# A change to a kernel

A Trainium2 kernel in Tile. Each change is traced through the code before it is run; then its result is given, and at the end why.

## The inputs

From the reference program:

~~~python
kernel_name = 'mk_seq_preln_d1_jaxref_r8_6f34af'
~~~

The reference program's inputs, by name, type and shape:

~~~text
L0_attn_x: float32 [4, 512, 256]
L0_attn_W_in: float32 [256, 256]
L0_attn_b_in: float32 [256]
L0_attn_W_gx: float32 [8, 32, 16]
L0_attn_b_gx: float32 [8, 16]
L0_attn_W_ga: float32 [8, 32, 16]
L0_attn_b_ga: float32 [8, 16]
L0_attn_a_real: float32 [128]
L0_attn_a_imag: float32 [128]
L0_attn_W_out: float32 [256, 256]
L0_attn_b_out: float32 [256]
L0_ffn_gate_w: float32 [32, 256]
L0_ffn_w11: float32 [32, 128, 256]
L0_ffn_w33: float32 [32, 128, 256]
L0_ffn_w22: float32 [32, 256, 128]
L0_ffn_sw1: float32 [256, 256]
L0_ffn_sw2: float32 [256, 256]
L0_ffn_sw3: float32 [256, 256]
~~~

## The kernel

This version passes the check below.

~~~python
import math
from contextlib import ExitStack
import concourse.bass as bass
import concourse.tile as tile
from concourse import mybir
from concourse.masks import make_identity
from concourse._compat import with_exitstack
F32 = mybir.dt.float32
AF = mybir.ActivationFunctionType
ALU = mybir.AluOpType
AX = mybir.AxisListType
PSUM = bass.MemoryType.PSUM
DRAM = bass.MemoryType.DRAM
P = 128
B, T, D = 4, 512, 256
KC = D // P
E, INTER = 32, 128
NSH = 2
G, TOPK_G, TOPK = 8, 4, 6
EPG = E // G
ROUTE_SCALE = 2.5
NT = T // P
EC = 4
CH = 32
NCH = T // CH
LN_EPS = 1e-5
TWO_PI = 2.0 * math.pi
MAGIC = 1.5 * 2.0**23
C_BIN, C_BGX, C_BGA, C_AR, C_AI, C_BOUT, NVEC = 0, 2, 3, 4, 5, 6, 8
@with_exitstack
def kernel_body(ctx, tc, x, w_in, w_gx, w_ga, vecs, w_out, gate, w11, w33, w22, sw1, sw3, sw2, out):
    nc = tc.nc
    V, A, PE, GP, SP = nc.vector, nc.scalar, nc.tensor, nc.gpsimd, nc.sync
    const = ctx.enter_context(tc.tile_pool(name="const", bufs=1))
    wts = ctx.enter_context(tc.tile_pool(name="wts", bufs=1))
    tmp = ctx.enter_context(tc.tile_pool(name="tmp", bufs=1))
    act2 = ctx.enter_context(tc.tile_pool(name="act2", bufs=2))
    ffn = ctx.enter_context(tc.tile_pool(name="ffn", bufs=2))
    small = ctx.enter_context(tc.tile_pool(name="small", bufs=2))
    dram = ctx.enter_context(tc.tile_pool(name="dram", bufs=2, space=DRAM))
    ps_a = ctx.enter_context(tc.tile_pool(name="ps_a", bufs=2, space=PSUM))
    ps_gu = ctx.enter_context(tc.tile_pool(name="ps_gu", bufs=2, space=PSUM))
    ps_y = ctx.enter_context(tc.tile_pool(name="ps_y", bufs=1, space=PSUM))
    def load_x(b):
        t = act2.tile([P, KC, T], F32, tag="x", name=f"x_{b}")
        SP.dma_start(out=t, in_=x[:, b])
        return t
    xs = {0: load_x(0)}
    vec = const.tile([P, NVEC], F32, name="vec")
    SP.dma_start(out=vec, in_=vecs)
    win_sb = const.tile([P, KC, D], F32, name="win_sb")
    SP.dma_start(out=win_sb, in_=w_in.rearrange("(k p) m -> p k m", p=P))
    nh, hi, hj = w_gx.shape
    hpk = nh // KC
    gws = []
    for name, w in (("wgx_sb", w_gx), ("wga_sb", w_ga)):
        t = const.tile([P, KC, hpk * hj], F32, name=name)
        GP.memset(t, 0.0)
        wv = w.rearrange("(k h) i j -> h i k j", k=KC)
        for h in range(hpk):
            SP.dma_start(out=t[h * hi : (h + 1) * hi, :, h * hj : (h + 1) * hj], in_=wv[h])
        gws.append(t)
    wgx_sb, wga_sb = gws
    wout_sb = const.tile([P, KC, D], F32, name="wout_sb")
    SP.dma_start(out=wout_sb, in_=w_out.rearrange("(k p) m -> p k m", p=P))
    gate_sb = const.tile([P, KC, E], F32, name="gate_sb")
    SP.dma_start(out=gate_sb, in_=gate)
    experts = []
    def load_experts(n, srcs, name):
        t1 = wts.tile([P, n, KC, INTER], F32, name=f"w1_{name}")
        t3 = wts.tile([P, n, KC, INTER], F32, name=f"w3_{name}")
        t2 = wts.tile([P, n, D], F32, name=f"w2_{name}")
        for t, s in zip((t1, t3, t2), srcs):
            SP.dma_start(out=t, in_=s)
        for i in range(n):
            experts.append((t1[:, i], t3[:, i], t2[:, i]))
    load_experts(NSH, (sw1, sw3, sw2), "sh")
    xs[1] = load_x(1)
    for c in range(E // EC):
        cut = slice(c * EC, (c + 1) * EC)
        load_experts(EC, (w11[:, cut], w33[:, cut], w22[:, cut]), f"e{c}")
    ident = const.tile([P, P], F32, name="ident")
    make_identity(nc, ident)
    ones = const.tile([P, P], F32, name="ones")
    V.memset(ones, 1.0 / D)
    eps = const.tile([P, 1], F32, name="eps")
    V.memset(eps, LN_EPS)
    keep = const.tile([P, T], F32, name="keep")
    V.memset(keep, 1.0)
    V.memset(keep.rearrange("p (c s) -> p c s", s=CH)[:, :, 0:1], 0.0)
    grp = const.tile([P, NT, G + 8 - TOPK_G], F32, name="grp")
    V.memset(grp, -1.0)
    cand = const.tile([P, NT, E + 8 - TOPK], F32, name="cand")
    V.memset(cand, -3.0)
    aim = const.tile([P, 1], F32, name="aim")
    V.tensor_scalar(aim, vec[:, C_AI : C_AI + 1], 1.0 / TWO_PI, None, ALU.mult)
    ar = vec[:, C_AR : C_AR + 1]
    sp_u = const.tile([P, 1], F32, name="sp_u")
    V.scalar_tensor_tensor(sp_u, ar, -1.0, ar, ALU.mult, ALU.max)
    A.activation(sp_u, sp_u, AF.Exp, scale=-1.0)
    sp_s = const.tile([P, 1], F32, name="sp_s")
    V.tensor_scalar(sp_s, sp_u, 2.0, None, ALU.add)
    V.reciprocal(sp_s, sp_s)
    V.tensor_mul(sp_s, sp_s, sp_u)
    sp_q = const.tile([P, 1], F32, name="sp_q")
    V.tensor_mul(sp_q, sp_s, sp_s)
    sp_p = const.tile([P, 1], F32, name="sp_p")
    V.memset(sp_p, 1.0 / 17.0)
    for n in (15, 13, 11, 9, 7, 5, 3, 1):
        V.tensor_scalar(sp_p, sp_p, sp_q, 1.0 / n, ALU.mult, ALU.add)
    V.tensor_mul(sp_p, sp_p, sp_s)
    sp_m = const.tile([P, 1], F32, name="sp_m")
    V.tensor_scalar(sp_m, ar, 0.0, None, ALU.max)
    V.scalar_tensor_tensor(sp_m, sp_p, 2.0, sp_m, ALU.mult, ALU.add)
    hlog = const.tile([P, 1], F32, name="hlog")
    V.tensor_scalar(hlog, sp_m, -4.0, None, ALU.mult)
    def layernorm(dst, src, b, which):
        mean = ps_a.tile([P, T], F32, tag="a", name=f"mean{which}_{b}")
        for k in range(KC):
            PE.matmul(mean, ones, src[:, k], start=(k == 0), stop=(k == KC - 1))
        for k in range(KC):
            V.tensor_tensor(dst[:, k], src[:, k], mean, ALU.subtract)
        sq = tmp.tile([P, KC, T], F32, tag="sq", name=f"sq{which}_{b}")
        A.activation(sq, dst, AF.Square)
        var = ps_a.tile([P, T], F32, tag="a", name=f"var{which}_{b}")
        for k in range(KC):
            PE.matmul(var, ones, sq[:, k], start=(k == 0), stop=(k == KC - 1))
        rstd = sq[:, 0]
        A.activation(rstd, var, AF.Sqrt, bias=eps)
        V.reciprocal(rstd, rstd)
        for k in range(KC):
            V.tensor_mul(dst[:, k], dst[:, k], rstd)
    def attention(b):
        def t512(tag):
            return tmp.tile([P, T], F32, tag=tag, name=f"{tag}_{b}")
        def fraction(dst, src, k):
            V.tensor_scalar(k, src, MAGIC, MAGIC, ALU.add, ALU.subtract)
            V.tensor_sub(dst, src, k)
        def sincos(s, c, turns):
            A.activation(c, turns, AF.Sin, scale=math.pi)
            A.activation(s, turns, AF.Sin, scale=TWO_PI)
            A.activation(c, c, AF.Square)
            V.tensor_scalar(c, c, -2.0, 1.0, ALU.mult, ALU.add)
        xb = xs[b]
        xn = tmp.tile([P, KC, T], F32, tag="xn", name=f"xn_{b}")
        layernorm(xn, xb, b, 1)
        xh = tmp.tile([P, KC, T], F32, tag="xh", name=f"xh_{b}")
        for m in range(KC):
            ph = ps_a.tile([P, T], F32, tag="a", name=f"ph_{b}_{m}")
            for k in range(KC):
                PE.matmul(ph, win_sb[:, k, m * P : (m + 1) * P], xn[:, k], start=(k == 0), stop=(k == KC - 1))
            A.activation(xh[:, m], ph, AF.Identity, bias=vec[:, C_BIN + m : C_BIN + m + 1])
        gx, ga = t512("gx"), t512("ga")
        for g, w, col in ((ga, wga_sb, C_BGA), (gx, wgx_sb, C_BGX)):
            pg = ps_a.tile([P, T], F32, tag="a", name=f"pg_{b}_{col}")
            half = w.shape[2]
            for k in range(KC):
                PE.matmul(pg[k * half : (k + 1) * half], w[:, k], xh[:, k], start=True, stop=True)
            A.activation(g, pg, AF.Sigmoid, bias=vec[:, col : col + 1])
        th, kk, s, c = t512("th"), t512("kk"), t512("s"), t512("c")
        V.tensor_scalar(th, ga, aim, None, ALU.mult)
        fraction(th, th, kk)
        ph = t512("ph")
        V.tensor_tensor_scan(ph, keep, th, 0.0, ALU.mult, ALU.add)
        phc = ph.rearrange("p (c s) -> p c s", s=CH)
        ck = small.tile([P, NCH], F32, tag="ck", name=f"ck_{b}")
        cs = small.tile([P, NCH], F32, tag="cs", name=f"cs_{b}")
        co = small.tile([P, NCH + 1], F32, tag="co", name=f"co_{b}")
        V.tensor_copy(cs, phc[:, :, CH - 1])
        fraction(cs, cs, ck)
        V.memset(co[:, 0:1], 0.0)
        V.tensor_tensor_scan(co[:, 1:], keep[:, 1 : NCH + 1], cs, 0.0, ALU.mult, ALU.add)
        V.tensor_tensor(phc, phc, co[:, :NCH].unsqueeze(2).to_broadcast([P, NCH, CH]), ALU.add)
        fraction(ph, ph, kk)
        sincos(s, c, th)
        sphi, cphi = t512("sphi"), t512("cphi")
        sincos(sphi, cphi, ph)
        u, r = kk, th
        A.activation(u, ga, AF.Tanh, scale=hlog)
        V.tensor_scalar(r, u, -1.0, 1.0, ALU.mult, ALU.add)
        V.reciprocal(r, r)
        V.scalar_tensor_tensor(u, u, 2.0, r, ALU.mult, ALU.mult)
        mag = t512("mag")
        V.tensor_scalar(mag, u, 1.0, None, ALU.add)
        V.scalar_tensor_tensor(u, u, 2.0, u, ALU.add, ALU.mult)
        V.scalar_tensor_tensor(r, u, 1.0, s, ALU.add, ALU.mult)
        V.tensor_mul(s, r, s)
        zr, zi = t512("zr"), t512("zi")
        V.scalar_tensor_tensor(zr, s, 2.0, u, ALU.mult, ALU.subtract)
        V.scalar_tensor_tensor(zi, r, -2.0, c, ALU.mult, ALU.mult)
        A.activation(s, zr, AF.Square)
        A.activation(c, zi, AF.Square)
        V.scalar_tensor_tensor(s, s, 1e-30, c, ALU.max, ALU.add)
        A.activation(s, s, AF.Sqrt)
        V.tensor_add(s, s, zr)
        wr, wi = zr, zi
        A.activation(wr, s, AF.Sqrt, scale=0.5)
        V.reciprocal(r, wr)
        V.scalar_tensor_tensor(wi, zi, 0.5, r, ALU.mult, ALU.mult)
        V.tensor_mul(wr, wr, gx)
        V.tensor_mul(wi, wi, gx)
        V.tensor_mul(r, wr, cphi)
        V.tensor_mul(u, wi, sphi)
        V.tensor_add(r, r, u)
        V.tensor_mul(wi, wi, cphi)
        V.tensor_mul(wr, wr, sphi)
        V.tensor_sub(wi, wi, wr)
        wr = r
        xr, xi = xh[:, 0], xh[:, 1]
        yr, yi = s, c
        V.tensor_mul(yr, wr, xr)
        V.tensor_mul(u, wi, xi)
        V.tensor_sub(yr, yr, u)
        V.tensor_mul(yi, wr, xi)
        V.tensor_mul(u, wi, xr)
        V.tensor_add(yi, yi, u)
        gr, gi = zr, zi
        V.tensor_tensor_scan(gr, mag, yr, 0.0, ALU.mult, ALU.add)
        V.tensor_tensor_scan(gi, mag, yi, 0.0, ALU.mult, ALU.add)
        h = tmp.tile([P, KC, T], F32, tag="xn", name=f"h_{b}")
        V.tensor_mul(h[:, 0], gr, cphi)
        V.tensor_mul(u, gi, sphi)
        V.tensor_sub(h[:, 0], h[:, 0], u)
        V.tensor_mul(h[:, 1], gr, sphi)
        V.tensor_mul(u, gi, cphi)
        V.tensor_add(h[:, 1], h[:, 1], u)
        x1 = act2.tile([P, KC, T], F32, tag="x1", name=f"x1_{b}")
        for m in range(KC):
            po = ps_a.tile([P, T], F32, tag="a", name=f"po_{b}_{m}")
            for k in range(KC):
                PE.matmul(po, wout_sb[:, k, m * P : (m + 1) * P], h[:, k], start=(k == 0), stop=(k == KC - 1))
            V.scalar_tensor_tensor(x1[:, m], po, vec[:, C_BOUT + m : C_BOUT + m + 1], xb[:, m], ALU.add, ALU.add)
        xn2 = act2.tile([P, KC, T], F32, tag="xn2", name=f"xn2_{b}")
        layernorm(xn2, x1, b, 2)
        return x1, xn2
    def route(b, xn2):
        def sm(tag, *shape):
            return small.tile([P, *shape], F32, tag=tag, name=f"{tag}_{b}")
        pl = ps_a.tile([P, NT, E], F32, tag="a", name=f"pl_{b}")
        for t in range(NT):
            for k in range(KC):
                PE.matmul(pl[:, t], xn2[:, k, t * P : (t + 1) * P], gate_sb[:, k], start=(k == 0), stop=(k == KC - 1))
        sc = sm("sc", NT, E)
        A.activation(sc, pl, AF.Sigmoid)
        V.tensor_reduce(grp[:, :, :G], sc.rearrange("p t (g e) -> p t g e", e=EPG), AX.X, ALU.max)
        top = sm("top", NT, 8)
        for t in range(NT):
            V.max(out=top[:, t], in_=grp[:, t])
        V.memset(top[:, :, TOPK_G:], -1.0)
        grep = sm("grep", NT, G + 8 - TOPK_G)
        for t in range(NT):
            V.match_replace(out=grep[:, t], in_to_replace=top[:, t], in_values=grp[:, t], imm_value=-2.0)
        gsel = sm("gsel", NT, G)
        V.tensor_scalar(gsel, grep[:, :, :G], -2.0, None, ALU.is_equal)
        gout = sm("gout", NT, G)
        V.tensor_scalar(gout, gsel, -1.0, None, ALU.add)
        def per_expert(v):
            return v.rearrange("p t g -> p (t g)").unsqueeze(2).to_broadcast([P, NT * G, EPG])
        w = sm("w", NT, E)
        wg = w.rearrange("p t (g e) -> p (t g) e", e=EPG)
        V.tensor_tensor(wg, sc.rearrange("p t (g e) -> p (t g) e", e=EPG), per_expert(gsel), ALU.mult)
        V.tensor_tensor(wg, wg, per_expert(gout), ALU.add)
        V.tensor_copy(cand[:, :, :E], w)
        top2 = sm("top2", NT, 8)
        for t in range(NT):
            V.max(out=top2[:, t], in_=cand[:, t])
        V.memset(top2[:, :, TOPK:], -3.0)
        crep = sm("crep", NT, E + 8 - TOPK)
        for t in range(NT):
            V.match_replace(out=crep[:, t], in_to_replace=top2[:, t], in_values=cand[:, t], imm_value=-2.0)
        V.scalar_tensor_tensor(w, crep[:, :, :E], -2.0, sc, ALU.is_equal, ALU.mult)
        den = sm("den", NT)
        V.tensor_reduce(den, w, AX.X, ALU.add)
        V.reciprocal(den, den)
        V.tensor_scalar(den, den, ROUTE_SCALE, None, ALU.mult)
        V.tensor_tensor(w, w, den.unsqueeze(2).to_broadcast([P, NT, E]), ALU.mult)
        pt = ps_a.tile([P, T], F32, tag="a", name=f"pt_{b}")
        for t in range(NT):
            PE.transpose(pt[:E, t * P : (t + 1) * P], w[:, t], ident)
        wT = small.tile([E, T], F32, tag="wT", name=f"wT_{b}")
        A.copy(wT, pt[:E])
        wd = dram.tile([E, T], F32, tag="wd", name=f"wd_{b}")
        SP.dma_start(out=wd, in_=wT)
        return wd
    def moe(b, x1, xn2, wd):
        n = NSH + E
        y = [ps_y.tile([P, T], F32, tag=f"y{m}", name=f"y_{b}_{m}") for m in range(KC)]
        bc = {}
        def down(i, a):
            for m in range(KC):
                PE.matmul(y[m], experts[i][2][:, m * P : (m + 1) * P], a, start=(i == 0), stop=(i == n - 1))
        before = None
        for i in range(n):
            w1, w3, _ = experts[i]
            e = i - NSH
            if e >= 0 and e % EC == 0:
                bc[e // EC] = ffn.tile([P, EC, T], F32, tag="bc", name=f"bc_{b}_{e}")
                SP.dma_start(out=bc[e // EC], in_=wd[e : e + EC].partition_broadcast(P))
            g = ps_gu.tile([P, T], F32, tag="g", name=f"g_{b}_{i}")
            v = ps_gu.tile([P, T], F32, tag="v", name=f"v_{b}_{i}")
            for dst, w in ((g, w1), (v, w3)):
                for k in range(KC):
                    PE.matmul(dst, w[:, k], xn2[:, k], start=(k == 0), stop=(k == KC - 1))
            if before is not None:
                down(*before)
            s = ffn.tile([P, T], F32, tag="silu", name=f"silu_{b}_{i}", bufs=3)
            A.activation(s, g, AF.Silu)
            if e >= 0:
                GP.tensor_tensor(s, s, bc[e // EC][:, e % EC], ALU.mult)
            a = ffn.tile([P, T], F32, tag="act", name=f"act_{b}_{i}")
            V.tensor_tensor(a, v, s, ALU.mult)
            before = (i, a)
        down(*before)
        for m in range(KC):
            o = ffn.tile([P, T], F32, tag="silu", name=f"o_{b}_{m}", bufs=3)
            V.tensor_tensor(o, y[m], x1[:, m], ALU.add)
            SP.dma_start(out=out[:, b, m], in_=o)
    ready = {}
    def front(b):
        x1, xn2 = attention(b)
        ready[b] = (x1, xn2, route(b, xn2))
    front(0)
    for b in range(B):
        if b + 1 < B:
            if b + 1 not in xs:
                xs[b + 1] = load_x(b + 1)
            front(b + 1)
        moe(b, *ready.pop(b))
def kernel(**inputs):
    import numpy as np
    import concourse.bacc as bacc
    from concourse.bass_utils import run_bass_kernel_spmd
    def get(name):
        return np.asarray(inputs[name])
    def attn(name):
        return get("L0_attn_" + name)
    def up(w):
        return w.reshape(-1, INTER, KC, P).transpose(3, 0, 2, 1)
    cols = [attn("b_in").reshape(2, P), attn("b_gx").reshape(1, P), attn("b_ga").reshape(1, P),
            attn("a_real").reshape(1, P), attn("a_imag").reshape(1, P), attn("b_out").reshape(2, P)]
    args = {
        "x": attn("x").reshape(B, T, KC, P).transpose(3, 0, 2, 1),
        "w_in": attn("W_in"),
        "w_gx": attn("W_gx"),
        "w_ga": attn("W_ga"),
        "vecs": np.concatenate(cols, 0).T,
        "w_out": attn("W_out"),
        "gate": get("L0_ffn_gate_w").reshape(E, KC, P).transpose(2, 1, 0),
        "w11": up(get("L0_ffn_w11")),
        "w33": up(get("L0_ffn_w33")),
        "w22": get("L0_ffn_w22").transpose(2, 0, 1),
        "sw1": up(get("L0_ffn_sw1")),
        "sw3": up(get("L0_ffn_sw3")),
        "sw2": get("L0_ffn_sw2").reshape(D, NSH, INTER).transpose(2, 1, 0),
    }
    nc = bacc.Bacc("TRN2", target_bir_lowering=False, num_devices=1)
    arrays, aps = {}, []
    for name, a in args.items():
        a = np.ascontiguousarray(a)
        arrays[f"in_{name}_dram"] = a
        aps.append(nc.dram_tensor(f"in_{name}_dram", a.shape, mybir.dt.from_np(a.dtype), kind="ExternalInput").ap())
    aps.append(nc.dram_tensor("out_dram", (P, B, KC, T), F32, kind="ExternalOutput").ap())
    with tile.TileContext(nc) as tc:
        kernel_body(tc, *aps)
    r = run_bass_kernel_spmd(nc, [arrays], core_ids=[0])
    got = r.results[0]["out_dram"]
    return np.ascontiguousarray(got.transpose(1, 3, 2, 0)).reshape(B, T, D)
~~~

## The check

Each version is built for the chip and then run in the instruction-level simulator with its race detector on. The run must end, and the outputs must be finite and agree with the reference within bounds. A version can fail by a data race, a semaphore race, a deadlock, NaN or inf, wrong values, a read of memory that it has not written, or a refusal by the build. The simulator fills memory that was never written with NaN and refuses most reads of bytes that still belong to an earlier tile. Tile gives a tile its slot at its first write; tiles of one tag take their slots in the order in which the code first writes them, while other ready work may be reordered; a deadlock over slots is found when the kernel is built.

## Change 1, to the kernel above

~~~diff
--- before.py
+++ after.py
@@ -6,11 +6,14 @@
 from concourse.masks import make_identity
 from concourse._compat import with_exitstack
 F32 = mybir.dt.float32
+I32 = mybir.dt.int32
 AF = mybir.ActivationFunctionType
 ALU = mybir.AluOpType
 AX = mybir.AxisListType
+ET = mybir.EngineType
 PSUM = bass.MemoryType.PSUM
 DRAM = bass.MemoryType.DRAM
+SYNC_DEP = mybir.DependencyInfo(mybir.DependencyClass.Sync, mybir.DependencyReason.DATA)
 P = 128
 B, T, D = 4, 512, 256
 KC = D // P
@@ -27,6 +30,15 @@
 TWO_PI = 2.0 * math.pi
 MAGIC = 1.5 * 2.0**23
 C_BIN, C_BGX, C_BGA, C_AR, C_AI, C_BOUT, NVEC = 0, 2, 3, 4, 5, 6, 8
+BPG = 4
+NG = B // BPG
+CAP = BPG * T
+ROWS = E * CAP
+NTILE = (TOPK * CAP - E) // P + E
+NTILE += NTILE % 2
+W_COL, D_COL, ROW = D, D + E, D + 2 * E
+NPART = TOPK + 1
+FAR = 1048576.0
 @with_exitstack
 def kernel_body(ctx, tc, x, w_in, w_gx, w_ga, vecs, w_out, gate, w11, w33, w22, sw1, sw3, sw2, out):
     nc = tc.nc
@@ -36,18 +48,20 @@
     tmp = ctx.enter_context(tc.tile_pool(name="tmp", bufs=1))
     act2 = ctx.enter_context(tc.tile_pool(name="act2", bufs=2))
     ffn = ctx.enter_context(tc.tile_pool(name="ffn", bufs=2))
-    small = ctx.enter_context(tc.tile_pool(name="small", bufs=2))
-    dram = ctx.enter_context(tc.tile_pool(name="dram", bufs=2, space=DRAM))
+    small = ctx.enter_context(tc.tile_pool(name="small", bufs=1))
+    dram = ctx.enter_context(tc.tile_pool(name="dram", bufs=1, space=DRAM))
     ps_a = ctx.enter_context(tc.tile_pool(name="ps_a", bufs=2, space=PSUM))
-    ps_gu = ctx.enter_context(tc.tile_pool(name="ps_gu", bufs=2, space=PSUM))
-    ps_y = ctx.enter_context(tc.tile_pool(name="ps_y", bufs=1, space=PSUM))
+    ps_m = ctx.enter_context(tc.tile_pool(name="ps_m", bufs=1, space=PSUM))
     def load_x(b):
-        t = act2.tile([P, KC, T], F32, tag="x", name=f"x_{b}")
+        t = tmp.tile([P, KC, T], F32, tag="x", name=f"x_{b}")
         SP.dma_start(out=t, in_=x[:, b])
         return t
     xs = {0: load_x(0)}
     vec = const.tile([P, NVEC], F32, name="vec")
     SP.dma_start(out=vec, in_=vecs)
+    bout = const.tile([1, D], F32, name="bout")
+    SP.dma_start(out=bout.rearrange("o (c p) -> o c p", p=P), in_=vecs[:, C_BOUT:].rearrange("(o p) c -> o c p", o=1),
+                 allow_slow_non_contiguous=True)
     win_sb = const.tile([P, KC, D], F32, name="win_sb")
     SP.dma_start(out=win_sb, in_=w_in.rearrange("(k p) m -> p k m", p=P))
     nh, hi, hj = w_gx.shape
@@ -65,33 +79,60 @@
     SP.dma_start(out=wout_sb, in_=w_out.rearrange("(k p) m -> p k m", p=P))
     gate_sb = const.tile([P, KC, E], F32, name="gate_sb")
     SP.dma_start(out=gate_sb, in_=gate)
-    experts = []
-    def load_experts(n, srcs, name):
-        t1 = wts.tile([P, n, KC, INTER], F32, name=f"w1_{name}")
-        t3 = wts.tile([P, n, KC, INTER], F32, name=f"w3_{name}")
-        t2 = wts.tile([P, n, D], F32, name=f"w2_{name}")
-        for t, s in zip((t1, t3, t2), srcs):
-            SP.dma_start(out=t, in_=s)
-        for i in range(n):
-            experts.append((t1[:, i], t3[:, i], t2[:, i]))
-    load_experts(NSH, (sw1, sw3, sw2), "sh")
-    xs[1] = load_x(1)
-    for c in range(E // EC):
-        cut = slice(c * EC, (c + 1) * EC)
-        load_experts(EC, (w11[:, cut], w33[:, cut], w22[:, cut]), f"e{c}")
+    s1 = wts.tile([P, NSH, KC, INTER], F32, name="s1")
+    s3 = wts.tile([P, NSH, KC, INTER], F32, name="s3")
+    s2 = wts.tile([P, NSH, D], F32, name="s2")
+    for t, s in ((s1, sw1), (s3, sw3), (s2, sw2)):
+        SP.dma_start(out=t, in_=s)
     ident = const.tile([P, P], F32, name="ident")
     make_identity(nc, ident)
     ones = const.tile([P, P], F32, name="ones")
-    V.memset(ones, 1.0 / D)
+    V.memset(ones, 1.0)
     eps = const.tile([P, 1], F32, name="eps")
     V.memset(eps, LN_EPS)
     keep = const.tile([P, T], F32, name="keep")
     V.memset(keep, 1.0)
     V.memset(keep.rearrange("p (c s) -> p c s", s=CH)[:, :, 0:1], 0.0)
+    before = const.tile([P, P], F32, name="before")
+    GP.affine_select(out=before, in_=ones, pattern=[[1, P]], compare_op=ALU.is_gt, fill=0.0, base=0, channel_multiplier=-1)
+    part = const.tile([P, 1], F32, name="part")
+    GP.iota(part, pattern=[[0, 1]], base=0, channel_multiplier=1, allow_small_or_imprecise_dtypes=True)
+    enum = const.tile([P, E], F32, name="enum")
+    GP.iota(enum, pattern=[[1, E]], base=0, channel_multiplier=0, allow_small_or_imprecise_dtypes=True)
+    left = const.tile([P, NT, E], F32, name="left")
+    GP.iota(left, pattern=[[0, NT], [-CAP, E]], base=ROWS, channel_multiplier=0, allow_small_or_imprecise_dtypes=True)
     grp = const.tile([P, NT, G + 8 - TOPK_G], F32, name="grp")
     V.memset(grp, -1.0)
     cand = const.tile([P, NT, E + 8 - TOPK], F32, name="cand")
     V.memset(cand, -3.0)
+    xg = [dram.tile([ROWS, ROW], F32, name=f"xg_{g}") for g in range(NG)]
+    zz = [dram.tile([NPART * CAP, D], F32, name=f"zz_{g}") for g in range(NG)]
+    blank = const.tile([P, ROW], F32, name="blank")
+    V.memset(blank, 0.0)
+    V.memset(blank[:, D_COL:], FAR)
+    fills = []
+    for g in range(NG):
+        fills.append(SP.dma_start(
+            out=xg[g].rearrange("(e c) d -> c e d", c=CAP)[:P],
+            in_=blank.unsqueeze(1).to_broadcast([P, E, ROW])))
+    puts = [[] for _ in range(NG)]
+    sums = [[] for _ in range(NG)]
+    def unordered(inst, earlier, key):
+        if earlier:
+            tc.declare_no_dep(inst.ins, group=key, reason="rows are distinct")
+        tc.add_to_no_dep_group(key, inst.ins)
+        earlier.append(inst)
+    def after(inst, others):
+        for o in others:
+            tc.add_manual_dep(inst.ins, o.ins.name, SYNC_DEP, reason="rows of a table")
+    w13 = wts.tile([P, E, KC, 2, INTER], F32, name="w13")
+    w2 = wts.tile([P, E, D], F32, name="w2")
+    for c in range(E // EC):
+        cut = slice(c * EC, (c + 1) * EC)
+        for e in range(c * EC, (c + 1) * EC):
+            SP.dma_start(out=w13[:, e, :, 0], in_=w11[:, e])
+            SP.dma_start(out=w13[:, e, :, 1], in_=w33[:, e])
+        SP.dma_start(out=w2[:, cut], in_=w22[:, cut])
     aim = const.tile([P, 1], F32, name="aim")
     V.tensor_scalar(aim, vec[:, C_AI : C_AI + 1], 1.0 / TWO_PI, None, ALU.mult)
     ar = vec[:, C_AR : C_AR + 1]
@@ -115,21 +156,22 @@
     hlog = const.tile([P, 1], F32, name="hlog")
     V.tensor_scalar(hlog, sp_m, -4.0, None, ALU.mult)
     def layernorm(dst, src, b, which):
-        mean = ps_a.tile([P, T], F32, tag="a", name=f"mean{which}_{b}")
+        st = small.tile([P, NT, 6], F32, tag="st", name=f"st{which}_{b}")
+        mv = small.tile([P, NT, 2], F32, tag="mv", name=f"mv{which}_{b}")
+        rstd = small.tile([P, NT], F32, tag="rstd", name=f"rstd{which}_{b}")
+        for j in range(NT):
+            V.bn_stats(st[:, j], src[j])
+            V.bn_aggr(mv[:, j], st[:, j])
+        A.activation(rstd, mv[:, :, 1], AF.Sqrt, bias=eps)
+        V.reciprocal(rstd, rstd)
+        for j in range(NT):
+            V.tensor_scalar(dst[j], src[j], mv[:, j, 0:1], rstd[:, j : j + 1], ALU.subtract, ALU.mult)
+    def to_features(dst, src, b, which):
         for k in range(KC):
-            PE.matmul(mean, ones, src[:, k], start=(k == 0), stop=(k == KC - 1))
-        for k in range(KC):
-            V.tensor_tensor(dst[:, k], src[:, k], mean, ALU.subtract)
-        sq = tmp.tile([P, KC, T], F32, tag="sq", name=f"sq{which}_{b}")
-        A.activation(sq, dst, AF.Square)
-        var = ps_a.tile([P, T], F32, tag="a", name=f"var{which}_{b}")
-        for k in range(KC):
-            PE.matmul(var, ones, sq[:, k], start=(k == 0), stop=(k == KC - 1))
-        rstd = sq[:, 0]
-        A.activation(rstd, var, AF.Sqrt, bias=eps)
-        V.reciprocal(rstd, rstd)
-        for k in range(KC):
-            V.tensor_mul(dst[:, k], dst[:, k], rstd)
+            pt = ps_a.tile([P, T], F32, tag="a", name=f"pt{which}_{b}_{k}")
+            for j in range(NT):
+                PE.transpose(pt[:, j * P : (j + 1) * P], src[j][:, k * P : (k + 1) * P], ident)
+            A.copy(dst[:, k], pt)
     def attention(b):
         def t512(tag):
             return tmp.tile([P, T], F32, tag=tag, name=f"{tag}_{b}")
@@ -141,9 +183,19 @@
             A.activation(s, turns, AF.Sin, scale=TWO_PI)
             A.activation(c, c, AF.Square)
             V.tensor_scalar(c, c, -2.0, 1.0, ALU.mult, ALU.add)
-        xb = xs[b]
-        xn = tmp.tile([P, KC, T], F32, tag="xn", name=f"xn_{b}")
-        layernorm(xn, xb, b, 1)
+        xb = xs.pop(b)
+        x1 = act2.tile([P, NT, D], F32, tag="x1", name=f"x1_{b}")
+        for q in range(NT // 2):
+            pt = ps_a.tile([P, 2, D], F32, tag="a", name=f"px_{b}_{q}")
+            for i in range(2):
+                j = 2 * q + i
+                for k in range(KC):
+                    PE.transpose(pt[:, i, k * P : (k + 1) * P], xb[:, k, j * P : (j + 1) * P], ident)
+            A.copy(x1[:, 2 * q : 2 * q + 2], pt)
+        xnt = tmp.tile([P, NT, D], F32, tag="f1", name=f"xnt_{b}")
+        layernorm([xnt[:, j] for j in range(NT)], [x1[:, j] for j in range(NT)], b, 1)
+        xn = tmp.tile([P, KC, T], F32, tag="f2", name=f"xn_{b}")
+        to_features(xn, [xnt[:, j] for j in range(NT)], b, 1)
         xh = tmp.tile([P, KC, T], F32, tag="xh", name=f"xh_{b}")
         for m in range(KC):
             ph = ps_a.tile([P, T], F32, tag="a", name=f"ph_{b}_{m}")
@@ -180,7 +232,7 @@
         V.tensor_scalar(r, u, -1.0, 1.0, ALU.mult, ALU.add)
         V.reciprocal(r, r)
         V.scalar_tensor_tensor(u, u, 2.0, r, ALU.mult, ALU.mult)
-        mag = t512("mag")
+        mag = ga
         V.tensor_scalar(mag, u, 1.0, None, ALU.add)
         V.scalar_tensor_tensor(u, u, 2.0, u, ALU.add, ALU.mult)
         V.scalar_tensor_tensor(r, u, 1.0, s, ALU.add, ALU.mult)
@@ -217,25 +269,27 @@
         gr, gi = zr, zi
         V.tensor_tensor_scan(gr, mag, yr, 0.0, ALU.mult, ALU.add)
         V.tensor_tensor_scan(gi, mag, yi, 0.0, ALU.mult, ALU.add)
-        h = tmp.tile([P, KC, T], F32, tag="xn", name=f"h_{b}")
+        h = tmp.tile([P, KC, T], F32, tag="f1", name=f"h_{b}")
         V.tensor_mul(h[:, 0], gr, cphi)
         V.tensor_mul(u, gi, sphi)
         V.tensor_sub(h[:, 0], h[:, 0], u)
         V.tensor_mul(h[:, 1], gr, sphi)
         V.tensor_mul(u, gi, cphi)
         V.tensor_add(h[:, 1], h[:, 1], u)
-        x1 = act2.tile([P, KC, T], F32, tag="x1", name=f"x1_{b}")
-        for m in range(KC):
-            po = ps_a.tile([P, T], F32, tag="a", name=f"po_{b}_{m}")
-            for k in range(KC):
-                PE.matmul(po, wout_sb[:, k, m * P : (m + 1) * P], h[:, k], start=(k == 0), stop=(k == KC - 1))
-            V.scalar_tensor_tensor(x1[:, m], po, vec[:, C_BOUT + m : C_BOUT + m + 1], xb[:, m], ALU.add, ALU.add)
-        xn2 = act2.tile([P, KC, T], F32, tag="xn2", name=f"xn2_{b}")
-        layernorm(xn2, x1, b, 2)
-        return x1, xn2
-    def route(b, xn2):
-        def sm(tag, *shape):
-            return small.tile([P, *shape], F32, tag=tag, name=f"{tag}_{b}")
+        for q in range(NT // 2):
+            po = ps_a.tile([P, 2, D], F32, tag="a", name=f"po_{b}_{q}")
+            for i in range(2):
+                j = 2 * q + i
+                for k in range(KC):
+                    PE.matmul(po[:, i], h[:, k, j * P : (j + 1) * P], wout_sb[:, k], start=(k == 0), stop=False)
+                PE.matmul(po[:, i], ones[0:1], bout, start=False, stop=True)
+            V.tensor_tensor(x1[:, 2 * q : 2 * q + 2], po, x1[:, 2 * q : 2 * q + 2], ALU.add)
+        return x1
+    counts = {}
+    def route(b, xn2, row):
+        g, first = divmod(b, BPG)
+        def sm(tag, *shape, dt=F32):
+            return small.tile([P, *shape], dt, tag=tag, name=f"{tag}_{b}")
         pl = ps_a.tile([P, NT, E], F32, tag="a", name=f"pl_{b}")
         for t in range(NT):
             for k in range(KC):
@@ -269,63 +323,224 @@
         for t in range(NT):
             V.match_replace(out=crep[:, t], in_to_replace=top2[:, t], in_values=cand[:, t], imm_value=-2.0)
         V.scalar_tensor_tensor(w, crep[:, :, :E], -2.0, sc, ALU.is_equal, ALU.mult)
+        sel = sm("sel", NT, E)
+        V.tensor_scalar(sel, crep[:, :, :E], -2.0, None, ALU.is_equal)
+        cnt = sm("cnt", NT + 1, E)
+        if first:
+            V.tensor_copy(cnt[:, 0], counts[b - 1][:, NT])
+        else:
+            V.memset(cnt[:, 0], 0.0)
+        for t in range(NT):
+            V.tensor_tensor(cnt[:, t + 1], cnt[:, t], sel[:, t], ALU.add)
+        counts[b] = cnt
+        pr = ps_a.tile([P, NT, E], F32, tag="a", name=f"pr_{b}")
+        PE.matmul(pr, before, sel, start=True, stop=False)
+        PE.matmul(pr, ones, cnt[:, :NT], start=False, stop=True)
+        v = sm("v", NT, E)
+        V.tensor_tensor(v, left, pr, ALU.subtract)
+        V.tensor_tensor(v, v, sel, ALU.mult)
+        tv = sm("tv", NT, 8)
+        for t in range(NT):
+            V.max(out=tv[:, t], in_=v[:, t])
+        pos = sm("pos", NT, 8, dt=I32)
+        V.tensor_scalar(pos, tv, -1.0, float(ROWS), ALU.mult, ALU.add)
         den = sm("den", NT)
         V.tensor_reduce(den, w, AX.X, ALU.add)
         V.reciprocal(den, den)
         V.tensor_scalar(den, den, ROUTE_SCALE, None, ALU.mult)
-        V.tensor_tensor(w, w, den.unsqueeze(2).to_broadcast([P, NT, E]), ALU.mult)
-        pt = ps_a.tile([P, T], F32, tag="a", name=f"pt_{b}")
-        for t in range(NT):
-            PE.transpose(pt[:E, t * P : (t + 1) * P], w[:, t], ident)
-        wT = small.tile([E, T], F32, tag="wT", name=f"wT_{b}")
-        A.copy(wT, pt[:E])
-        wd = dram.tile([E, T], F32, tag="wd", name=f"wd_{b}")
-        SP.dma_start(out=wd, in_=wT)
-        return wd
-    def moe(b, x1, xn2, wd):
-        n = NSH + E
-        y = [ps_y.tile([P, T], F32, tag=f"y{m}", name=f"y_{b}_{m}") for m in range(KC)]
-        bc = {}
-        def down(i, a):
-            for m in range(KC):
-                PE.matmul(y[m], experts[i][2][:, m * P : (m + 1) * P], a, start=(i == 0), stop=(i == n - 1))
-        before = None
-        for i in range(n):
-            w1, w3, _ = experts[i]
-            e = i - NSH
-            if e >= 0 and e % EC == 0:
-                bc[e // EC] = ffn.tile([P, EC, T], F32, tag="bc", name=f"bc_{b}_{e}")
-                SP.dma_start(out=bc[e // EC], in_=wd[e : e + EC].partition_broadcast(P))
-            g = ps_gu.tile([P, T], F32, tag="g", name=f"g_{b}_{i}")
-            v = ps_gu.tile([P, T], F32, tag="v", name=f"v_{b}_{i}")
-            for dst, w in ((g, w1), (v, w3)):
+        V.tensor_tensor(row[:, :, W_COL:D_COL], w, den.unsqueeze(2).to_broadcast([P, NT, E]), ALU.mult)
+        ki = sm("ki", NT, E)
+        for t in range(NT):
+            V.tensor_tensor_scan(ki[:, t], ones[:, :E], sel[:, t], 0.0, ALU.mult, ALU.add)
+        for t in range(NT):
+            V.tensor_scalar(row[:, t, D_COL:], ki[:, t], float(CAP), tokens[first * NT + t], ALU.mult, ALU.add)
+        for t in range(NT):
+            for k in range(TOPK):
+                i = GP.indirect_dma_start(
+                    out=xg[g][:, :], out_offset=bass.IndirectOffsetOnAxis(ap=pos[:, t, k : k + 1], axis=0),
+                    in_=row[:, t], in_offset=None, bounds_check=ROWS - 1, oob_is_err=False)
+                unordered(i, puts[g], f"puts{g}")
+                after(i, [fills[g]])
+    tokens = []
+    for t in range(BPG * NT):
+        c = const.tile([P, 1], F32, name=f"token{t}")
+        V.tensor_scalar(c, part, float(t * P - CAP), None, ALU.add)
+        tokens.append(c)
+    def shared(b, x1, xn2):
+        g, first = divmod(b, BPG)
+        a = tmp.tile([P, NSH, T], F32, tag="f1", name=f"sa_{b}")
+        for i in range(NSH):
+            pg = ps_m.tile([P, T], F32, tag="gu", name=f"sg_{b}_{i}", bufs=2)
+            pu = ps_m.tile([P, T], F32, tag="gu", name=f"su_{b}_{i}", bufs=2)
+            for dst, w in ((pg, s1), (pu, s3)):
                 for k in range(KC):
-                    PE.matmul(dst, w[:, k], xn2[:, k], start=(k == 0), stop=(k == KC - 1))
-            if before is not None:
-                down(*before)
-            s = ffn.tile([P, T], F32, tag="silu", name=f"silu_{b}_{i}", bufs=3)
-            A.activation(s, g, AF.Silu)
-            if e >= 0:
-                GP.tensor_tensor(s, s, bc[e // EC][:, e % EC], ALU.mult)
-            a = ffn.tile([P, T], F32, tag="act", name=f"act_{b}_{i}")
-            V.tensor_tensor(a, v, s, ALU.mult)
-            before = (i, a)
-        down(*before)
-        for m in range(KC):
-            o = ffn.tile([P, T], F32, tag="silu", name=f"o_{b}_{m}", bufs=3)
-            V.tensor_tensor(o, y[m], x1[:, m], ALU.add)
-            SP.dma_start(out=out[:, b, m], in_=o)
-    ready = {}
+                    PE.matmul(dst, w[:, i, k], xn2[:, k], start=(k == 0), stop=(k == KC - 1))
+            A.activation(a[:, i], pg, AF.Silu)
+            V.tensor_tensor(a[:, i], pu, a[:, i], ALU.mult)
+        for q in range(NT // 2):
+            py = ps_m.tile([P, 2, D], F32, tag="y", name=f"sy_{b}_{q}", bufs=2)
+            for i in range(2):
+                j = 2 * q + i
+                for k in range(NSH):
+                    PE.matmul(py[:, i], a[:, k, j * P : (j + 1) * P], s2[:, k], start=(k == 0), stop=(k == NSH - 1))
+            V.tensor_tensor(x1[:, 2 * q : 2 * q + 2], py, x1[:, 2 * q : 2 * q + 2], ALU.add)
+        at = TOPK * CAP + first * T
+        SP.dma_start(out=zz[g][at : at + T].rearrange("(j p) d -> p j d", p=P), in_=x1)
     def front(b):
-        x1, xn2 = attention(b)
-        ready[b] = (x1, xn2, route(b, xn2))
-    front(0)
-    for b in range(B):
+        x1 = attention(b)
         if b + 1 < B:
-            if b + 1 not in xs:
-                xs[b + 1] = load_x(b + 1)
-            front(b + 1)
-        moe(b, *ready.pop(b))
+            xs[b + 1] = load_x(b + 1)
+        row = act2.tile([P, NT, ROW], F32, tag="row", name=f"row_{b}", bufs=1)
+        layernorm([row[:, j, :D] for j in range(NT)], [x1[:, j] for j in range(NT)], b, 2)
+        xn2 = tmp.tile([P, KC, T], F32, tag="f2", name=f"xn2_{b}")
+        to_features(xn2, [row[:, j, :D] for j in range(NT)], b, 2)
+        route(b, xn2, row)
+        shared(b, x1, xn2)
+    def tables(g):
+        def sm(tag, *shape, dt=F32):
+            return small.tile([P, *shape], dt, tag=tag, name=f"{tag}_{g}", bufs=1)
+        pc = ps_a.tile([P, E], F32, tag="a", name=f"pc_{g}")
+        PE.matmul(pc, ones, counts[(g + 1) * BPG - 1][:, NT], start=True, stop=True)
+        n, nt, cum, base = sm("tn", E), sm("tnt", E), sm("tcum", E), sm("tbase", E)
+        V.tensor_copy(n, pc)
+        V.tensor_scalar(nt, n, 1.0 / P, (P - 1) / (2.0 * P), ALU.mult, ALU.add)
+        V.tensor_scalar(nt, nt, MAGIC, MAGIC, ALU.add, ALU.subtract)
+        V.tensor_tensor_scan(cum, ones[:, :E], nt, 0.0, ALU.mult, ALU.add)
+        V.tensor_sub(base, cum, nt)
+        le, ec = sm("tle", E), sm("tec", 1)
+        V.tensor_scalar(le, cum, part, 0.0, ALU.is_le, ALU.add, accum_out=ec)
+        V.tensor_scalar(ec, ec, float(E - 1), None, ALU.min)
+        oh, jk, bt, nn = sm("toh", E), sm("tjk", E), sm("tbt", 1), sm("tnn", 1)
+        V.scalar_tensor_tensor(jk, enum, ec, base, ALU.is_equal, ALU.mult, accum_out=bt)
+        V.scalar_tensor_tensor(oh, enum, ec, n, ALU.is_equal, ALU.mult, accum_out=nn)
+        off, lim, col = sm("toff", 1), sm("tlim", 1), sm("tcol", 3)
+        V.tensor_sub(off, part, bt)
+        V.tensor_scalar(off, off, float(P), None, ALU.mult)
+        V.tensor_scalar(lim, nn, float(-P), 0.0, ALU.add, ALU.max)
+        V.tensor_tensor(lim, lim, off, ALU.min)
+        V.tensor_copy(col[:, 0:1], ec)
+        V.tensor_scalar(col[:, 1:2], ec, float(CAP), lim, ALU.mult, ALU.add)
+        V.tensor_sub(col[:, 2:3], off, lim)
+        pt = ps_a.tile([P, P], F32, tag="a", name=f"ptt_{g}")
+        PE.transpose(pt[:3], col, ident)
+        reg = small.tile([3, P], I32, tag="treg", name=f"treg_{g}", bufs=1)
+        V.tensor_copy(reg, pt[:3])
+        dg = sm("tdg", 2, P)
+        V.tensor_scalar(dg[:, 0], ident, col[:, 0:1], None, ALU.mult)
+        V.tensor_scalar(dg[:, 1], ident, col[:, 2:3], None, ALU.mult)
+        pb = ps_a.tile([P, 2, P], F32, tag="a", name=f"pb_{g}")
+        PE.matmul(pb, ones, dg, start=True, stop=True)
+        et, had = sm("tet", P), sm("thad", P)
+        V.tensor_copy(et, pb[:, 0])
+        V.tensor_scalar(had, pb[:, 1], part, FAR, ALU.is_gt, ALU.mult)
+        return reg, et, had
+    NR = 8
+    def moe(g, reg, et, had):
+        regs = {}
+        def number(t, which, engine, most):
+            c, i = divmod(t, NR)
+            if (c, which) not in regs:
+                _, regs[c, which] = nc.values_load_multi_w_load_instructions(
+                    reg[which : which + 1, c * NR : (c + 1) * NR], engines=[engine], min_val=0, max_val=most,
+                    skip_runtime_bounds_check_because="both are clamped where they are computed")
+            return regs[c, which][i]
+        st = {}
+        def read(p):
+            rows = ffn.tile([P, 2, ROW], F32, tag="rows", name=f"rows_{g}_{p}", bufs=3)
+            for i in range(2):
+                d = SP.dma_start(out=rows[:, i], in_=xg[g][bass.ds(number(2 * p + i, 1, ET.SP, ROWS - P), P), :])
+                after(d, puts[g])
+            st[p] = [rows]
+        def spread(p):
+            rows = st[p][0]
+            pt = ps_m.tile([P, 2, KC, P], F32, tag="xt", name=f"pxt_{g}_{p}")
+            for i in range(2):
+                for k in range(KC):
+                    PE.transpose(pt[:, i, k], rows[:, i, k * P : (k + 1) * P], ident)
+            xt = ffn.tile([P, 2, KC, P], F32, tag="xt", name=f"xt_{g}_{p}")
+            A.copy(xt, pt)
+            oh = ffn.tile([P, 2, E], F32, tag="oh", name=f"oh_{g}_{p}")
+            ee = et[:, 2 * p : 2 * p + 2].unsqueeze(2).to_broadcast([P, 2, E])
+            V.tensor_tensor(oh, enum.unsqueeze(1).to_broadcast([P, 2, E]), ee, ALU.is_equal)
+            pick = ffn.tile([P, 2, 2, E], F32, tag="pick", name=f"pick_{g}_{p}")
+            V.tensor_tensor(pick, rows[:, :, D:].rearrange("p i (w e) -> p i w e", e=E),
+                            oh.unsqueeze(2).to_broadcast([P, 2, 2, E]), ALU.mult)
+            cd = ffn.tile([P, 2, 2], F32, tag="cd", name=f"cd_{g}_{p}")
+            V.tensor_reduce(cd, pick, AX.X, ALU.add)
+            place = ffn.tile([P, 2], I32, tag="place", name=f"place_{g}_{p}", bufs=4)
+            V.tensor_tensor(place, cd[:, :, 1], had[:, 2 * p : 2 * p + 2], ALU.add)
+            st[p] = [xt, cd, place]
+        def up(p):
+            xt, cd, place = st[p]
+            gu = ps_m.tile([P, 2, 2, INTER], F32, tag="gu", name=f"gu_{g}_{p}", bufs=2)
+            for i in range(2):
+                e = number(2 * p + i, 0, ET.PE, E - 1)
+                for k in range(KC):
+                    PE.matmul(gu[:, i], xt[:, i, k], w13[:, bass.ds(e, 1), k].rearrange("p o w i -> p (o w i)"),
+                              start=(k == 0), stop=(k == KC - 1))
+            s = ffn.tile([P, 2, INTER], F32, tag="silu", name=f"silu_{g}_{p}")
+            A.activation(s, gu[:, :, 0], AF.Silu)
+            a = ffn.tile([P, 2, INTER], F32, tag="act", name=f"act_{g}_{p}")
+            for i in range(2):
+                V.scalar_tensor_tensor(a[:, i], s[:, i], cd[:, i, 0:1], gu[:, i, 1], ALU.mult, ALU.mult)
+            st[p] = [a, place]
+        def down(p):
+            a, place = st.pop(p)
+            pt = ps_m.tile([P, 2, P], F32, tag="at", name=f"pat_{g}_{p}")
+            for i in range(2):
+                PE.transpose(pt[:, i], a[:, i], ident)
+            at = ffn.tile([P, 2, P], F32, tag="at", name=f"at_{g}_{p}")
+            V.tensor_copy(at, pt)
+            py = ps_m.tile([P, 2, D], F32, tag="y", name=f"y_{g}_{p}", bufs=2)
+            for i in range(2):
+                e = number(2 * p + i, 0, ET.PE, E - 1)
+                PE.matmul(py[:, i], at[:, i], w2[:, bass.ds(e, 1)].rearrange("p o d -> p (o d)"), start=True, stop=True)
+            y = ffn.tile([P, 2, D], F32, tag="ysb", name=f"ysb_{g}_{p}")
+            A.copy(y, py)
+            for i in range(2):
+                s = GP.indirect_dma_start(
+                    out=zz[g][: TOPK * CAP], out_offset=bass.IndirectOffsetOnAxis(ap=place[:, i : i + 1], axis=0),
+                    in_=y[:, i], in_offset=None, bounds_check=TOPK * CAP - 1, oob_is_err=False)
+                unordered(s, sums[g], f"sums{g}")
+        n = NTILE // 2
+        for p in range(n + 2):
+            if p == 0:
+                read(0)
+                read(1)
+            if p + 2 < n:
+                read(p + 2)
+            if p < n:
+                spread(p)
+            if 0 <= p - 1 < n:
+                up(p - 1)
+            if 0 <= p - 2 < n:
+                down(p - 2)
+    def combine(g):
+        for first in range(BPG):
+            b = g * BPG + first
+            o = tmp.tile([P, KC, T], F32, tag="f2", name=f"o_{b}")
+            for j in range(NT):
+                at = first * T + j * P
+                z = ffn.tile([P, NPART, D], F32, tag="z", name=f"z_{b}_{j}", bufs=1)
+                d = SP.dma_start(out=z, in_=zz[g].rearrange("(k t) d -> t k d", k=NPART)[at : at + P])
+                after(d, sums[g])
+                acc = ffn.tile([P, D], F32, tag="acc", name=f"acc_{b}_{j}")
+                V.tensor_reduce(acc, z.rearrange("p k d -> p d k"), AX.X, ALU.add)
+                pt = ps_a.tile([P, KC, P], F32, tag="a", name=f"pz_{b}_{j}")
+                for k in range(KC):
+                    PE.transpose(pt[:, k], acc[:, k * P : (k + 1) * P], ident)
+                A.copy(o[:, :, j * P : (j + 1) * P], pt)
+            SP.dma_start(out=out[:, b], in_=o)
+    def fronts(g):
+        for b in range(g * BPG, (g + 1) * BPG):
+            front(b)
+        return tables(g)
+    ready = fronts(0)
+    for g in range(NG):
+        then = fronts(g + 1) if g + 1 < NG else None
+        moe(g, *ready)
+        combine(g)
+        ready = then
 def kernel(**inputs):
     import numpy as np
     import concourse.bacc as bacc
~~~

### Trace

**Step 1. The diff, in order.**
- Constants: `BPG = 4`, `NG = 1`, `CAP = 2048`, `ROWS = 65536`, `ROW = 320`, `NPART = 7`. `NTILE` is (12288-32)//128 + 32 = 127, then 128.
- Pools: `small` and `dram` go from `bufs=2` to `bufs=1`; `ps_gu` and `ps_y` become `ps_m`. `x` moves to `tmp`, one slot.
- New constants: `bout`, `before`, `part`, `enum`, `left`, `blank`, tokens. `ones` becomes 1.0.
- DRAM tables `xg`, `zz`, with fills, no-dep groups and manual dependencies. Weights become `w13`, `w2`, `s1..s3`.
- `layernorm` uses bn_stats on token-major rows; `to_features` transposes back.
- `attention`: x1 token-major, tags `f1`/`f2`, `mag = ga`, output bias by a one-row matmul.
- `route`: new `sel`, `cnt`, `v`, `tv`, `pos`, `ki`, and scatters to `xg`. The dict `counts` keeps `cnt` across batches.
- `shared`, `tables`, `moe` and `combine` replace the dense expert loop.

**Step 2. PSUM.** `ps_a` tag `a` has 2 banks. `ps_m`: `gu` 2, `y` 2, `xt` 1, `at` 1. That is 8 of 8. Largest tiles: `gu` 2·2·128·4 = 2048 bytes, `pxt` 2048, `y` 2·256·4 = 2048. Each fits one bank.

**Step 3. SBUF in bytes per partition, padding small tiles to 32.**
- const: vec 32, bout 1024, win 2048, gates 1024, wout 2048, gate 256, ident 512, ones 512, eps 32, keep 2048, before 512, part 32, enum 128, left 512, grp 192, cand 544, blank 1280, seven scalars 224, sixteen tokens 512. Sum 13472.
- wts: 6144 + 65536 + 32768 = 104448.
- tmp: x, f1, f2, xh at 4096, and eleven 2048 tiles: 38912.
- act2: x1 8192 and row 5120: 13312.
- ffn: rows 7680, xt 4096, oh 512, pick 1024, cd 64, place 128, silu 2048, act 2048, at 2048, ysb 4096, z 7168, acc 2048: 32960.
- small: about 8768 with single slots.

The total is 211872. The Trainium skill's SBUF page gives 224 KiB less 16 KiB of descriptor scratch, so about 208 KiB. Roughly 1,000 bytes remain; it fits on this count, narrowly.

**Step 4. Tags in one slot: does any tile get its first write from an instruction that reads the previous tile of the same tag?**

x: `xb = xs.pop(b)`. The last reads of `x_b` are the transposes into `px`; `load_x(b + 1)` is written after `attention(b)` in the code, and its DMA reads only DRAM. The slot frees. `f1` runs `xnt`, `h`, `sa`: `xnt` is last read by `to_features`, before `h` is written; `h` is last read by `po`, before `sa`. `f2` runs `xn`, then `xn2`, whose last readers are route and shared; the next batch's `xn` follows, and after the last batch the `o` of `combine`. These close.

`mag = ga`: `u` is computed by `A.activation(u, ga, AF.Tanh, scale=hlog)` before `V.tensor_scalar(mag, u, ...)` overwrites it, and `th` has already used `ga`. No later reader wants the old value.

**Step 5. The tag `cnt`.** In `route`, `sm` calls `small.tile([P, *shape], dt, tag=tag, name=f"{tag}_{b}")` with no `bufs`, so the pool's `bufs=1` holds: one slot of 640 bytes.

Trip b = 0: `divmod(0, 4)` gives g = 0, first = 0. `V.memset(cnt[:, 0], 0.0)` is the first write of `cnt_0`, which takes the slot. Four adds fill columns 1 to 4, `pr` reads columns 0 to 3, and `counts[0] = cnt`.

Trip b = 1: first = 1, so the branch is `V.tensor_copy(cnt[:, 0], counts[b - 1][:, NT])`. Its output is the first write of `cnt_1`; its input is `cnt_0[:, 4]`. `cnt_1` needs the sole slot before this copy can be issued. That slot returns when `cnt_0` is released, and the release depends on all accessors of `cnt_0`, this very copy among them. The copy waits for a slot that only the copy's completion can free.

Is there another way out? The tag appears only here; `tables` uses `tn`, `tnt` and so on. No reordering helps, since the two ends are one instruction. Nothing copies column NT to a differently tagged tile first. The copies of trips b = 2 and b = 3 have the same shape but are never reached. The cycle exists on every schedule.

**Step 6. Other single-slot carries.** `row` has `bufs=1`: `row_b` is read by `to_features` and the 24 scatters of its batch, then `layernorm` of b+1 writes anew from `x1`. No self-reading first write. `st`, `mv`, `rstd` are each consumed inside `layernorm`. `z` at `bufs=1` is refilled by DMA from DRAM after its reduce. These close.

**Step 7. Table arithmetic, briefly.** For a selected token `left - pr` is ROWS - e·CAP - rank, positive, so `pos` is e·CAP + rank. Unselected entries are 0, and only k < 6 is used. `D_COL` holds `ki·CAP + t·P - CAP + p`, so the first chosen expert goes to rows 0 to 2047. Unused rows hold `FAR`, and `bounds_check=TOPK * CAP - 1` drops them. At most 127 tiles can be real, and `number` covers 16 chunks of 8.

**Step 8. Orders around the tables.** `after(i, [fills[g]])` puts scatters behind fills, `after(d, puts[g])` puts reads behind scatters, and `after(d, sums[g])` puts the combine's reads behind the scatters into `zz`. Shared rows start at `TOPK * CAP`, apart from the scattered rows. No race shows here.

**Step 9. Operand rules.** GpSimd's instructions touch only SBUF and DRAM. `V.tensor_tensor(x1..., po, x1..., ALU.add)` has one PSUM input, as the skill's PSUM page requires. In `po`, the second half's `start=True` clears bits of a bank whose first half is already complete, which is harmless because that half receives no further accumulation.

**Step 10. Weighing.** The narrow SBUF total is a possible refusal, but it adds up below the limit. The certain fault is the `cnt` copy for batch 1, with `bufs=1` and a first write that reads the preceding tile. The forecast is a deadlock over slots, which the build should report before any value is computed.

Verdict before the run: it deadlocks (chance of passing: 4 in 100).

### Result

The version deadlocked.

~~~text
DeadlockException: Deadlock detected!
Tile cnt_1_869 (needed by I-870, InstTensorCopy from kernel.py::330) is waiting for a slot of tag 'cnt' of pool 'small' (bufs=1); all of that tag's slots are held by cnt_0_504.
Tile row_2_1158 (needed by I-1172, InstTensorScalarPtr from kernel.py::168) is waiting for a slot of tag 'row' of pool 'act2' (bufs=1); all of that tag's slots are held by row_1_793.
If the tiles on a line above must be live at the same time, raise bufs= for their tag or give some of them another tag.
  line 578, in kernel: with tile.TileContext(nc) as tc:
~~~

## Trying a fix

Step 5 found it: `cnt_1_869`, first written by I-870, waits for the single slot of `cnt_0_504`, which I-870 also reads. `row_2_1158` likely only follows, since batch 1's scatters need `cnt_1`. Reusing one `cnt` across a group removes the second slot request.

~~~diff
--- before.py
+++ after.py
@@ -326,8 +326,9 @@
         sel = sm("sel", NT, E)
         V.tensor_scalar(sel, crep[:, :, :E], -2.0, None, ALU.is_equal)
-        cnt = sm("cnt", NT + 1, E)
         if first:
-            V.tensor_copy(cnt[:, 0], counts[b - 1][:, NT])
+            cnt = counts[b - 1]
+            V.tensor_copy(cnt[:, 0], cnt[:, NT])
         else:
+            cnt = sm("cnt", NT + 1, E)
             V.memset(cnt[:, 0], 0.0)
         for t in range(NT):
~~~

Batches 1 to 3 now copy column 4 to column 0 of the same tile, so no new slot is needed and the space total stays at 211872. The copy must follow the previous batch's `pr` reads, a dependency that closes no cycle; `tables` still reads the last column 4. The main risk is a fault in the table stages that the deadlock hid, such as register use or the DMA orders. Passing is likely. Chance of passing: 82 in 100.

The patched version passed the check.

The pass confirms that `cnt` was the only fault this check finds: `row` was left alone, so its wait did follow from the first one, as the try said was likely. The patched version was not run on a chip. The patch cures the fault and keeps the running count. Batch b + 1 may not overwrite `cnt` until `pr` of batch b has read it.

## Why change 1 failed

The deciding rule is that a tile takes its slot at its first write, while the release of the earlier tile depends on all its accessors. In one slot, a first write that reads the earlier tile therefore waits on itself. The patched `route` makes that copy an ordinary read and write inside a tile that already holds its slot.

Before the change no count was carried between batches, and `small` had `bufs=2`.

On a chip. The build stops while the instructions are being ordered, so no program exists and nothing reaches a chip.

The trace in hindsight. The forecast of a deadlock was right, and Step 5 decided it. One sentence of Step 7 is too broad: "Unused rows hold `FAR`" is true only of the first 128 rows of each expert, because the fill writes `[:P]` of `CAP`. Unused rows past them are never filled and never read, so nothing turns on it.

The parts listed in Step 3 do add up to its total. The patched version asks for no more space than the failing one and passes, so the doubt in Step 10 about a refusal over space is settled for it.

Step 6 is right that `row` has no first write that reads its own predecessor; the patched version keeps `row` as it is.

To carry over. When a change gives a tag a single slot and carries a value from one trip's tile to the next, check whether the new tile's first write, or an instruction that depends on that write, uses the old tile of the same tag. If one does, give that tag at least two slots, pass the value through a tile of another tag, or carry it inside one tile that is kept across the trips.
